# Rebalancing of the per-unit schedule across the DMA queue, GpSimd, ScalarE and VectorE: row order of transfers, row-gate scaling, gate order and row sums

A Trainium2 kernel in raw Bass, reviewed for correctness before it was run.

## The reference

~~~python
import numpy as np
import jax
import jax.numpy as jnp
def _softmax(x, axis=-1):
    return jax.nn.softmax(x, axis=axis)
def _gelu(x):
    return jax.nn.gelu(x, approximate=True)
def _silu(x):
    return jax.nn.silu(x)
def _sigmoid(x):
    return jax.nn.sigmoid(x)
def _layernorm(x, axis=-1, eps=1e-5):
    m = jnp.mean(x, axis=axis, keepdims=True)
    v = jnp.var(x, axis=axis, keepdims=True)
    return (x - m) / jnp.sqrt(v + eps)
def _scatter_add(tgt, idx, src, axis=0):
    return tgt.at[idx].add(src)
def _segment_sum(src, seg, n):
    return jax.ops.segment_sum(src, seg, n)
kernel_name = 'mk_conv_preact_d1_conv_nchw512_a931c7'
def setup_inputs(seed: int = 0):
    np.random.seed(seed)
    _w = jnp.asarray
    def _rec_inputs():
        import jax
        import jax.numpy as jnp
        _gk = jax.random.key(seed)
        x = -7.109e-05 + 0.9999 * jax.random.normal(jax.random.fold_in(_gk, 1), (8, 512, 128, 128), jnp.float32)
        return x
    x = _rec_inputs()
    def _L0_conv_setup():
        import jax, jax.numpy as jnp
        import numpy as np
        GROUPS = 32
        C = 512
        CG = C // GROUPS
        B, H, W = (8, 128, 128)
        EPS = 1e-05
        def _gn(x, w, b):
            m = jnp.mean(x, axis=(2, 3), keepdims=True)
            v = jnp.mean((x - m) ** 2, axis=(2, 3), keepdims=True)
            xn = (x - m) * jax.lax.rsqrt(v + EPS)
            return xn * w[None, :, None, None] + b[None, :, None, None]
        def _conv1x1(x, w, b):
            return jnp.einsum('nchw,oc->nohw', x, w) + b[None, :, None, None]
        key = jax.random.key(seed)
        ks = jax.random.split(key, 12)
        s = lambda k, shape: jax.random.normal(k, shape, dtype=jnp.float32) * 0.05
        return {'x': jax.random.normal(ks[0], (B, C, H, W), dtype=jnp.float32), 'w_cc': s(ks[1], (CG, 2 * CG)), 'b_cc': s(ks[2], (CG,)), 'gn1_w': jnp.ones((CG,), jnp.float32), 'gn1_b': jnp.zeros((CG,), jnp.float32), 'w_s1': s(ks[3], (CG, CG)), 'b_s1': s(ks[4], (CG,)), 'w_ph': s(ks[5], (CG, CG)), 'b_ph': s(ks[6], (CG,)), 'w_pw': s(ks[7], (CG, CG)), 'b_pw': s(ks[8], (CG,)), 'w_s3': s(ks[9], (CG, CG, 3, 3)), 'b_s3': s(ks[10], (CG,)), 'gn2_w': jnp.ones((CG,), jnp.float32), 'gn2_b': jnp.zeros((CG,), jnp.float32)}
    _L0_conv_all = _L0_conv_setup()
    _L0_conv_in = {k: v for k, v in _L0_conv_all.items() if k in ('w_cc', 'b_cc', 'gn1_w', 'gn1_b', 'w_s1', 'b_s1', 'w_ph', 'b_ph', 'w_pw', 'b_pw', 'w_s3', 'b_s3', 'gn2_w', 'gn2_b', )}
    del _L0_conv_all
    return {
        "x": x,
        "L0_conv_w_cc": _L0_conv_in["w_cc"],
        "L0_conv_b_cc": _L0_conv_in["b_cc"],
        "L0_conv_gn1_w": _L0_conv_in["gn1_w"],
        "L0_conv_gn1_b": _L0_conv_in["gn1_b"],
        "L0_conv_w_s1": _L0_conv_in["w_s1"],
        "L0_conv_b_s1": _L0_conv_in["b_s1"],
        "L0_conv_w_ph": _L0_conv_in["w_ph"],
        "L0_conv_b_ph": _L0_conv_in["b_ph"],
        "L0_conv_w_pw": _L0_conv_in["w_pw"],
        "L0_conv_b_pw": _L0_conv_in["b_pw"],
        "L0_conv_w_s3": _L0_conv_in["w_s3"],
        "L0_conv_b_s3": _L0_conv_in["b_s3"],
        "L0_conv_gn2_w": _L0_conv_in["gn2_w"],
        "L0_conv_gn2_b": _L0_conv_in["gn2_b"],
    }
def reference(x, L0_conv_w_cc, L0_conv_b_cc, L0_conv_gn1_w, L0_conv_gn1_b, L0_conv_w_s1, L0_conv_b_s1, L0_conv_w_ph, L0_conv_b_ph, L0_conv_w_pw, L0_conv_b_pw, L0_conv_w_s3, L0_conv_b_s3, L0_conv_gn2_w, L0_conv_gn2_b):
    import jax
    import jax.numpy as jnp
    def _L0_conv_ref(x, w_cc, b_cc, gn1_w, gn1_b, w_s1, b_s1, w_ph, b_ph, w_pw, b_pw, w_s3, b_s3, gn2_w, gn2_b):
        import jax, jax.numpy as jnp
        import numpy as np
        GROUPS = 32
        C = 512
        CG = C // GROUPS
        B, H, W = (8, 128, 128)
        EPS = 1e-05
        def _gn(x, w, b):
            m = jnp.mean(x, axis=(2, 3), keepdims=True)
            v = jnp.mean((x - m) ** 2, axis=(2, 3), keepdims=True)
            xn = (x - m) * jax.lax.rsqrt(v + EPS)
            return xn * w[None, :, None, None] + b[None, :, None, None]
        def _conv1x1(x, w, b):
            return jnp.einsum('nchw,oc->nohw', x, w) + b[None, :, None, None]
        b, c, h, w = x.shape
        gx = x.reshape(b * GROUPS, c // GROUPS, h, w)
        gap = jnp.mean(gx, axis=(2, 3), keepdims=True)
        gmp = jnp.max(gx, axis=(2, 3), keepdims=True)
        ch = _conv1x1(jnp.concatenate([gap, gmp], axis=1), w_cc, b_cc)
        channel_weight = jax.nn.sigmoid(_gn(ch, gn1_w, gn1_b))
        x_h = jnp.mean(gx, axis=3, keepdims=True)
        x_w = jnp.mean(gx, axis=2, keepdims=True).transpose(0, 1, 3, 2)
        hw = _conv1x1(jnp.concatenate([x_h, x_w], axis=2), w_s1, b_s1)
        xh, xw = (hw[:, :, :h], hw[:, :, h:])
        pos_h = jax.nn.sigmoid(_conv1x1(xh, w_ph, b_ph))
        pos_w = jax.nn.sigmoid(_conv1x1(xw.transpose(0, 1, 3, 2), w_pw, b_pw))
        sx = gx * pos_h * pos_w
        sx = jax.lax.conv_general_dilated(sx, w_s3, (1, 1), 'SAME', dimension_numbers=('NCHW', 'OIHW', 'NCHW')) + b_s3[None, :, None, None]
        spatial_weight = jax.nn.sigmoid(_gn(sx, gn2_w, gn2_b))
        out = gx * (channel_weight * spatial_weight)
        return out.reshape(b, c, h, w)
    def _gn(v, G=32, eps=1e-5):
        B_, C_, H_, W_ = v.shape
        g = v.reshape(B_, G, C_ // G, H_, W_)
        m = jnp.mean(g, axis=(2, 3, 4), keepdims=True)
        s = jnp.var(g, axis=(2, 3, 4), keepdims=True)
        return ((g - m) / jnp.sqrt(s + eps)).reshape(v.shape)
    def _ln_c(v, eps=1e-6):
        m = jnp.mean(v, axis=1, keepdims=True)
        s = jnp.var(v, axis=1, keepdims=True)
        return (v - m) / jnp.sqrt(s + eps)
    def _ln_t(v, eps=1e-5):
        m = jnp.mean(v, axis=-1, keepdims=True)
        s = jnp.var(v, axis=-1, keepdims=True)
        return (v - m) / jnp.sqrt(s + eps)
    def _to_tokens(v):
        B_, C_, H_, W_ = v.shape
        return v.reshape(B_, C_, H_ * W_).transpose(0, 2, 1)
    def _from_tokens(t, like):
        B_, C_, H_, W_ = like.shape
        return t.transpose(0, 2, 1).reshape(B_, C_, H_, W_)
    x = x + _L0_conv_ref(_gn(x), L0_conv_w_cc, L0_conv_b_cc, L0_conv_gn1_w, L0_conv_gn1_b, L0_conv_w_s1, L0_conv_b_s1, L0_conv_w_ph, L0_conv_b_ph, L0_conv_w_pw, L0_conv_b_pw, L0_conv_w_s3, L0_conv_b_s3, L0_conv_gn2_w, L0_conv_gn2_b)
    return x
_drawn_inputs = setup_inputs
def setup_inputs(seed=0):
    import zlib
    import numpy as np
    out = dict(_drawn_inputs(seed))
    spreads = {'L0_conv_gn1_w': (1.0, 0.2),
     'L0_conv_gn1_b': (0.0, 0.8),
     'L0_conv_gn2_w': (1.0, 0.6),
     'L0_conv_gn2_b': (0.0, 0.8)}
    factors = {'L0_conv_w_s1': 22.983,
     'L0_conv_b_s1': 8.0,
     'L0_conv_w_ph': 8.0,
     'L0_conv_b_ph': 8.0,
     'L0_conv_w_pw': 8.0,
     'L0_conv_b_pw': 8.0,
     'L0_conv_b_s3': 64.0}
    for name, (base, spread) in spreads.items():
        noise = np.random.default_rng([zlib.crc32(name.encode()), seed]).standard_normal(out[name].shape)
        drawn = base * np.exp(spread * noise) if base else spread * noise
        out[name] = jnp.asarray(drawn.astype(out[name].dtype))
    for name, factor in factors.items():
        out[name] = (out[name] * factor).astype(out[name].dtype)
    return out
~~~

## The kernel before

This version passed the check below.

~~~python
from contextlib import ExitStack
import concourse.bass as bass
from concourse import mybir
F32 = mybir.dt.float32
BF16 = mybir.dt.bfloat16
ALU = mybir.AluOpType
ACT = mybir.ActivationFunctionType
AX_X = mybir.AxisListType.X
P = 128
N, C, HT, W = 8, 512, 128, 128
CG = 16
RB = P // CG
NB = HT // RB
GROUPS = N * C // CG
PIX = HT * W
WP = W + 2
UNITS = GROUPS // 2
XS = 6
EPS = 1e-5
KW = 3
BB = 4
BANKS = NB // BB
PAIRS = RB // 2
QUAD = 2 * CG
ROW_TILE = P // 2
W_LOADS = 3
PER = XS
LATE = BANKS + 1 + 2 * RB
def conv_attention(nc, x, by_channel, same_channel, row_masks, out):
    x_g = x.rearrange("n (g c) (b r) w -> (n g) r c b w", c=CG, r=RB)
    out_g = out.rearrange("n (g c) (b r) w -> (n g) r c b w", c=CG, r=RB)
    with ExitStack() as ctx:
        def sb(name, shape, dt=F32):
            return ctx.enter_context(nc.sbuf_tensor(name, shape, dt))
        def psum(name, shape):
            return ctx.enter_context(nc.psum_tensor(name, shape, F32))
        def sem(name):
            return ctx.enter_context(nc.semaphore(name))
        xt = sb("xt", [P, XS, 2, NB, W])
        gated = sb("gated", [P, 2, 2, NB + 2, WP])
        sp_buf = sb("sp_buf", [P, 4, NB, W])
        junk = sb("junk", [P, 3, NB * W], BF16)
        weights = sb("weights", [P, by_channel.shape[1]])
        masks = sb("masks", [P, 3, RB])
        mask_pix = sb("mask_pix", [P, RB])
        W_conv = sb("W_conv", [P, KW, P])
        w_part = sb("w_part", [P, 2, KW, P])
        W_s1h = sb("W_s1h", [P, P])
        W_s1w = sb("W_s1w", [P, P])
        W_rows = sb("W_rows", [P, P])
        W_cols = sb("W_cols", [P, P])
        b_pos = sb("b_pos", [P, 2])
        W_ph = sb("W_ph", [P, P])
        W_pw = sb("W_pw", [P, P])
        W_gap = sb("W_gap", [P, P])
        W_gmp = sb("W_gmp", [P, P])
        W_gap_m = sb("W_gap_m", [P, P])
        W_ch_m = sb("W_ch_m", [P, P])
        M_all = sb("M_all", [P, P])
        M_chan = sb("M_chan", [P, P])
        S_chan = sb("S_chan", [P, P])
        sums = sb("sums", [P, 2, 2, NB])
        fold8 = sb("fold8", [P, 2, 8, W])
        fold4 = sb("fold4", [P, 2, 4, W])
        W_rows_m = sb("W_rows_m", [P, P])
        W_cols_m = sb("W_cols_m", [P, P])
        mx = sb("mx", [P, 2, 2])
        all_in = sb("all_in", [P, XS, 4])
        late_in = sb("late_in", [P, 2, LATE])
        early_in = sb("early_in", [P, 2, 1 + BANKS])
        gmx = sb("gmx", [P, 2, 2])
        negm = sb("negm", [P, XS, 2])
        var_e = sb("var_e", [P, 2, 4])
        rstd = sb("rstd", [P, XS, 4])
        gate_h = sb("gate_h", [P, 2, 2, NB])
        gate_hr = sb("gate_hr", [P, 2, 2, NB])
        gate_w = sb("gate_w", [P, 2, 2, W])
        ch = sb("ch", [P, 4, 2])
        cgate = sb("cgate", [P, 2, 2])
        kfac = sb("kfac", [P, XS, 2])
        consts = sb("consts", [P, 8])
        share2 = sb("share2", [P, 4, BANKS])
        negm2 = sb("negm2", [P, 4])
        var2_e = sb("var2_e", [P, 4])
        rstd2 = sb("rstd2", [P, 4])
        scale2 = sb("scale2", [P, 4])
        bias2 = sb("bias2", [P, 4])
        conv_ps = psum("conv_ps", [P, BANKS, BB, W])
        norm_ps = psum("norm_ps", [P, 512])
        pos_ps = psum("pos_ps", [P, 512])
        gn2_ps = psum("gn2_ps", [P, 512])
        cw_ps = psum("cw_ps", [P, 512])
        w_in = sem("w_in")
        w_dve = sem("w_dve")
        w_pe = sem("w_pe")
        w_pool = sem("w_pool")
        x_in = [[sem(f"x_in{s}{j}") for j in range(2)] for s in range(XS)]
        stored = [sem(f"stored{s}") for s in range(4)]
        sums_done = sem("sums_done")
        tot_done = sem("tot_done")
        mx_done = sem("mx_done")
        mxx_done = sem("mxx_done")
        all_mm = sem("all_mm")
        negm_done = sem("negm_done")
        sq_done = sem("sq_done")
        var_done = sem("var_done")
        rstd_done = sem("rstd_done")
        fold8_done = sem("fold8_done")
        fold4_done = sem("fold4_done")
        pos_mm = sem("pos_mm")
        gates_done = sem("gates_done")
        ghr_done = sem("ghr_done")
        gp_done = sem("gp_done")
        mod_done = sem("mod_done")
        conv_mm = sem("conv_mm")
        evac = sem("evac")
        bank_free = sem("bank_free")
        upper_mm = sem("upper_mm")
        upper_ready = sem("upper_ready")
        late_mm = sem("late_mm")
        early_mm = sem("early_mm")
        negm2_done = sem("negm2_done")
        sq2_done = sem("sq2_done")
        var2_done = sem("var2_done")
        rstd2_done = sem("rstd2_done")
        aff2 = sem("aff2")
        sig2 = sem("sig2")
        fin_a = sem("fin_a")
        final = sem("final")
        gmx_done = sem("gmx_done")
        ch_mm = sem("ch_mm")
        ch_var = sem("ch_var")
        ch_norm = sem("ch_norm")
        cgate_done = sem("cgate_done")
        kfac_done = sem("kfac_done")
        def row_partitions(r):
            at = QUAD * (r // 2) + r % 2
            return slice(at, QUAD * (r // 2 + 1), 2)
        def later(n, first):
            return not isinstance(n, int) or n >= first
        def real(u):
            return not isinstance(u, int) or 0 <= u < UNITS
        def turns(eng, body):
            first, last = 1, (UNITS - 4) // PER
            for t in range(1 - XS, first * PER):
                body(t, t % PER, t // PER)
            with eng.Fori(first, last) as turn:
                for q in range(PER):
                    body(turn * PER + q, q, turn)
            for t in range(last * PER, UNITS + 1):
                body(t, t % PER, t // PER)
        def loads(k, q, d):
            return 16 * RB * (k + (q + d) // XS + 1)
        ends = [0]
        for k in (2 * CG, KW * 3 * CG, CG, CG, CG, len(_VECS)):
            ends.append(ends[-1] + k)
        wcc_rep, wconv_rep, ws1_rep, wph_rep, wpw_rep, vec = [
            weights[:, i:e] for i, e in zip(ends[:-1], ends[1:])]
        wcc_rep = wcc_rep.rearrange("p (s o) -> p s o", s=2)
        wconv_rep = wconv_rep.rearrange("p (kw kh o) -> p kw kh o", kw=KW, kh=3)
        V = {n: vec[:, i:i + 1] for i, n in enumerate(_VECS)}
        LATE_MEAN2 = slice(0, BANKS)
        LATE_VAR2 = slice(BANKS, BANKS + 1)
        MAXIMA = slice(BANKS + 1, LATE)
        EARLY_VAR2 = slice(2, 3)
        EARLY_MEAN2 = slice(3, 3 + BANKS)
        def after_late(t):
            return t + 4
        block = ctx.enter_context(nc.Block())
        @block.sync
        def _(sp):
            sp.dma_start(weights[:, :], by_channel).then_inc(w_in, 16)
            sp.dma_start(S_chan[:, :], same_channel).then_inc(w_in, 16)
            sp.dma_start(masks[:], row_masks).then_inc(w_in, 16)
            def body(t, q, k):
                def group(rows, n):
                    size = CG * PIX
                    at = n * size if isinstance(n, int) else sp.snap(n * size)
                    first = rows[0, 0]
                    return [bass.AP(tensor=first.tensor, offset=at + r * W, ap=[list(d) for d in first.ap])
                            for r in range(RB)]
                def load(v, vs, j):
                    if real(v):
                        come = group(x_g, 2 * v + j)
                        if later(v, XS):
                            sp.wait_ge(final, 2 * (v - XS) + j + 1)
                        for r in range(RB):
                            sp.dma_start(xt[row_partitions(r), vs, j], come[r]).then_inc(x_in[vs][j], 16)
                def store(u, s, j):
                    if real(u):
                        g = 2 * (s % 2) + j
                        to = group(out_g, 2 * u + j)
                        sp.wait_ge(final, 2 * u + j + 1)
                        for r in range(RB):
                            sp.dma_start(to[r], sp_buf[row_partitions(r), g]).then_inc(stored[g], 16)
                store(t - 1, (q - 1) % XS, 0)
                store(t - 1, (q - 1) % XS, 1)
                load(t + XS - 1, (q + XS - 1) % XS, 0)
                load(t + XS - 1, (q + XS - 1) % XS, 1)
            turns(sp, body)
            for g in range(4):
                sp.wait_ge(stored[g], 16 * RB * (GROUPS // 4))
        @block.gpsimd
        def _(pool):
            nc.gpsimd.memset(M_all[:, :], 1.0 / (CG * PIX)).then_inc(w_pool, 1)
            nc.gpsimd.memset(consts[:, 0:4], -0.5).then_inc(w_pool, 1)
            nc.gpsimd.memset(consts[:, 4:8], EPS).then_inc(w_pool, 1)
            nc.gpsimd.memset(var_e[:], 1.0).then_inc(w_pool, 1)
            nc.gpsimd.memset(all_in[:], 0.0).then_inc(w_pool, 1)
            nc.gpsimd.memset(late_in[:], 0.0).then_inc(w_pool, 1)
            pool.wait_ge(w_pool, 6)
            pool.wait_ge(w_in, 16 * W_LOADS)
            def rstd2_power(u, s, j):
                g = 2 * (s % 2) + j
                n = 2 * u + j
                pool.wait_ge(var2_done, n + 1)
                if later(n, 4):
                    pool.wait_ge(aff2, 2 * (n - 3))
                nc.gpsimd.tensor_tensor(rstd2[:, g:g + 1], var2_e[:, g:g + 1], consts[:, 0:1],
                                        ALU.pow).then_inc(rstd2_done, 1)
            def gate_products(u, s, j):
                d = s % 2
                if j == 0:
                    pool.wait_ge(ghr_done, u + 1)
                    pool.wait_ge(gates_done, 4 * u + 4)
                if later(u, 2):
                    pool.wait_ge(conv_mm, 8 * (u - 2) + 4 * (j + 1))
                nc.gpsimd.tensor_tensor(gated[:, d, j, 1:1 + NB, 1:1 + W],
                                        gate_w[:, d, j].unsqueeze(1).to_broadcast([P, NB, W]),
                                        gate_hr[:, d, j].unsqueeze(2).to_broadcast([P, NB, W]),
                                        ALU.mult).then_inc(gp_done, 1)
            def rstd_power(u, s):
                if real(u):
                    pool.wait_ge(var_done, u + 1)
                if real(u - 1):
                    pool.wait_ge(ch_var, 6 * (u - 1) + 6)
                if later(u, XS):
                    pool.wait_ge(final, 2 * (u - XS) + 2)
                first = 0 if real(u) else 2
                nc.gpsimd.tensor_tensor(rstd[:, s, first:4], var_e[:, s % 2, first:4], consts[:, first:4],
                                        ALU.pow).then_inc(rstd_done, 1)
            def end_factor(u, s):
                pool.wait_ge(cgate_done, u + 1)
                if later(u, XS):
                    pool.wait_ge(final, 2 * (u - XS) + 2)
                nc.gpsimd.tensor_tensor(kfac[:, s], cgate[:, s % 2], rstd[:, s, 0:2], ALU.mult).then_inc(kfac_done, 1)
            def body(t, q, k):
                a, sa = t + 1, (q + 1) % XS
                b, sb_ = t - 1, (q - 1) % XS
                c, sc = t + 2, (q + 2) % XS
                if real(a):
                    gate_products(a, sa, 0)
                    gate_products(a, sa, 1)
                if real(b):
                    rstd2_power(b, sb_, 0)
                if real(t):
                    end_factor(t, q)
                if real(b):
                    rstd2_power(b, sb_, 1)
                if real(c) or real(a):
                    rstd_power(c, sc)
            turns(pool, body)
        @block.scalar
        def _(act):
            act.wait_ge(w_in, 16 * W_LOADS)
            act.wait_ge(w_pool, 6)
            def evacuate(u, s, n):
                j, k = n // BANKS, n % BANKS
                g = 2 * (s % 2) + j
                act.wait_ge(conv_mm, 8 * u + n + 1)
                if k == 0:
                    if later(u, 2):
                        act.wait_ge(stored[g], 8 * RB * (u - s % 2))
                sums2 = late_in[:, s % 2, k:k + 1] if j == 0 else early_in[:, s % 2, 1 + k:2 + k]
                nc.scalar.activation(sp_buf[:, g, k * BB:(k + 1) * BB], conv_ps[:, k], ACT.Identity,
                                     bias=V["b_s3"], accum_out=sums2).then_inc(evac, 1)
            def square2(u, s, j):
                g = 2 * (s % 2) + j
                n = 2 * u + j
                if j == 0:
                    act.wait_ge(late_mm, after_late(u))
                    sums2 = gn2_ps[:, LATE_MEAN2]
                else:
                    act.wait_ge(early_mm, u + 1)
                    sums2 = cw_ps[:, EARLY_MEAN2]
                if later(n, 4):
                    act.wait_ge(sig2, n - 3)
                nc.scalar.activation(share2[:, g], sums2, ACT.Copy, scale=-1.0,
                                     accum_out=negm2[:, g:g + 1]).then_inc(negm2_done, 1)
                act.wait_ge(negm2_done, n + 1)
                act.wait_ge(evac, BANKS * (n + 1))
                if later(n, 1):
                    act.wait_ge(sq2_done, n)
                squares = early_in[:, s % 2, 0:1] if j == 0 else late_in[:, (s + 1) % 2, BANKS:BANKS + 1]
                nc.scalar.activation(junk[:, 2], sp_buf[:, g].rearrange("p b w -> p (b w)"), ACT.Square,
                                     bias=negm2[:, g:g + 1], accum_out=squares).then_inc(sq2_done, 1)
            def variance2(u, s, j):
                g = 2 * (s % 2) + j
                n = 2 * u + j
                if j == 0:
                    act.wait_ge(early_mm, u + 1)
                    squares2 = cw_ps[:, EARLY_VAR2]
                else:
                    act.wait_ge(late_mm, after_late(u + 1))
                    squares2 = gn2_ps[:, LATE_VAR2]
                if later(n, 4):
                    act.wait_ge(rstd2_done, n - 3)
                nc.scalar.activation(var2_e[:, g:g + 1], squares2, ACT.Identity,
                                     bias=consts[:, 4:5]).then_inc(var2_done, 1)
            def spatial_gate(u, s, j):
                g = 2 * (s % 2) + j
                n = 2 * u + j
                act.wait_ge(rstd2_done, n + 1)
                if later(n, 4):
                    act.wait_ge(sig2, n - 3)
                nc.scalar.activation(scale2[:, g:g + 1], rstd2[:, g:g + 1], ACT.Copy,
                                     scale=V["gn2_w"]).then_inc(aff2, 1)
                act.wait_ge(aff2, 2 * n + 1)
                nc.scalar.activation(bias2[:, g:g + 1], negm2[:, g:g + 1], ACT.Identity,
                                     scale=scale2[:, g:g + 1], bias=V["gn2_b"]).then_inc(aff2, 1)
                act.wait_ge(aff2, 2 * n + 2)
                act.wait_ge(sq2_done, n + 1)
                flat = sp_buf[:, g].rearrange("p b w -> p (b w)")
                nc.scalar.activation(flat, flat, ACT.Sigmoid, scale=scale2[:, g:g + 1],
                                     bias=bias2[:, g:g + 1]).then_inc(sig2, 1)
            def square1(u, s, j, come):
                if j == 0:
                    act.wait_ge(negm_done, u + 1)
                act.wait_ge(x_in[s][j], come)
                if later(u, 1):
                    act.wait_ge(sq_done, 2 * u + j - 1)
                nc.scalar.activation(junk[:, j], xt[:, s, j].rearrange("p b w -> p (b w)"), ACT.Square,
                                     bias=negm[:, s, j:j + 1], accum_out=all_in[:, (s + 1) % XS, j:j + 1]).then_inc(sq_done, 1)
            def gates(u, s):
                d = s % 2
                pos = pos_ps[:, 0:2 * (NB + W)].rearrange("p (j n) -> p j n", j=2)
                act.wait_ge(pos_mm, u + 1)
                act.wait_ge(rstd_done, u + 1)
                for j in range(2):
                    nc.scalar.activation(gate_h[:, d, j], pos[:, j, 0:NB], ACT.Sigmoid,
                                         scale=rstd[:, s, j:j + 1], bias=b_pos[:, 0:1]).then_inc(gates_done, 1)
                if later(u, 2):
                    act.wait_ge(gp_done, 2 * (u - 1))
                for j in range(2):
                    nc.scalar.activation(gate_w[:, d, j], pos[:, j, NB:NB + W], ACT.Sigmoid,
                                         scale=rstd[:, s, j:j + 1], bias=b_pos[:, 1:2]).then_inc(gates_done, 1)
            def channel_variance(u, s):
                act.wait_ge(ch_mm, u + 1)
                if later(u, 1):
                    act.wait_ge(cgate_done, u)
                for j in range(2):
                    nc.scalar.activation(ch[:, 0, j:j + 1], cw_ps[:, j:j + 1], ACT.Identity,
                                         scale=rstd[:, s, j:j + 1], bias=V["b_cc"]).then_inc(ch_var, 1)
                for j in range(2):
                    act.wait_ge(ch_var, 6 * u + j + 1)
                    nc.scalar.activation(ch[:, 1, j:j + 1], ch[:, 0, j:j + 1], ACT.Identity, scale=-1.0,
                                         bias=ch[:, 0, j:j + 1]).then_inc(ch_var, 1)
                act.wait_ge(ch_var, 6 * u + 4)
                nc.scalar.activation(ch[:, 2], ch[:, 1], ACT.Square).then_inc(ch_var, 1)
                act.wait_ge(ch_var, 6 * u + 5)
                if later(u, 1):
                    act.wait_ge(rstd_done, u)
                nc.scalar.activation(var_e[:, (s + 1) % 2, 2:4], ch[:, 2], ACT.Identity,
                                     bias=consts[:, 4:5]).then_inc(ch_var, 1)
            def channel_gate(u, s):
                act.wait_ge(rstd_done, u + 2)
                for j in range(2):
                    nc.scalar.activation(ch[:, 3, j:j + 1], ch[:, 1, j:j + 1], ACT.Copy,
                                         scale=rstd[:, (s + 1) % XS, 2 + j:3 + j]).then_inc(ch_norm, 1)
                act.wait_ge(ch_norm, 2 * u + 2)
                if later(u, 2):
                    act.wait_ge(kfac_done, u - 1)
                nc.scalar.activation(cgate[:, s % 2], ch[:, 3], ACT.Sigmoid, scale=V["gn1_w"],
                                     bias=V["gn1_b"]).then_inc(cgate_done, 1)
            def body(t, q, k):
                a, sa = t + 1, (q + 1) % XS
                b, sb_ = t - 1, (q - 1) % XS
                c, sc = t + 2, (q + 2) % XS
                if real(b):
                    evacuate(b, sb_, 7)
                if real(a):
                    gates(a, sa)
                if real(t):
                    channel_gate(t, q)
                if real(c):
                    square1(c, sc, 0, loads(k, q, 2))
                if real(t):
                    evacuate(t, q, 0)
                if real(c):
                    square1(c, sc, 1, loads(k, q, 2))
                if real(t):
                    evacuate(t, q, 1)
                if real(b):
                    variance2(b, sb_, 0)
                    square2(b, sb_, 1)
                if real(t):
                    evacuate(t, q, 2)
                if real(b):
                    spatial_gate(b, sb_, 0)
                if real(t):
                    evacuate(t, q, 3)
                    evacuate(t, q, 4)
                if real(a):
                    channel_variance(a, sa)
                if real(t):
                    evacuate(t, q, 5)
                if real(b):
                    variance2(b, sb_, 1)
                if real(t):
                    square2(t, q, 0)
                if real(b):
                    spatial_gate(b, sb_, 1)
                if real(t):
                    evacuate(t, q, 6)
            turns(act, body)
        @block.vector
        def _(dve):
            made = [0]
            def link(ins):
                made[0] += 1
                ins.then_inc(w_dve, 1)
                dve.wait_ge(w_dve, made[0])
            dve.wait_ge(w_in, 16 * W_LOADS)
            def expand(dst, rep, mask):
                by_row = mask.rearrange("p (q t) -> p q t", t=2)
                for pair in range(PAIRS):
                    link(nc.vector.tensor_tensor(
                        dst[:, QUAD * pair:QUAD * (pair + 1)].rearrange("p (o t) -> p o t", t=2),
                        rep.unsqueeze(2).to_broadcast([P, CG, 2]),
                        by_row[:, pair].unsqueeze(1).to_broadcast([P, CG, 2]), ALU.mult))
            for kw in range(KW):
                expand(W_conv[:, kw], wconv_rep[:, kw, 1], masks[:, 1])
                for i, kh in enumerate((0, 2)):
                    expand(w_part[:, i, kw], wconv_rep[:, kw, kh], masks[:, kh])
                    link(nc.vector.tensor_tensor(W_conv[:, kw], W_conv[:, kw], w_part[:, i, kw], ALU.add))
            expand(W_s1h[:, :], ws1_rep[:, :], masks[:, 1])
            expand(W_ph[:, :], wph_rep[:, :], masks[:, 1])
            expand(W_pw[:, :], wpw_rep[:, :], masks[:, 1])
            expand(W_gmp[:, :], wcc_rep[:, 1], masks[:, 1])
            for dst, rep in ((W_s1w, ws1_rep[:, :]), (W_gap, wcc_rep[:, 0])):
                for pair in range(PAIRS):
                    link(nc.vector.tensor_scalar(
                        dst[:, QUAD * pair:QUAD * (pair + 1)].rearrange("p (o t) -> p o t", t=2),
                        rep.unsqueeze(2).to_broadcast([P, CG, 2]), 1.0 / RB, None, ALU.mult))
            link(nc.vector.tensor_tensor(W_ch_m[:, :], W_gap[:, :], W_gmp[:, :], ALU.add))
            link(nc.vector.tensor_scalar(W_gap_m[:, :], W_gap[:, :], 1.0 / (NB * W), None, ALU.mult))
            link(nc.vector.tensor_scalar(M_chan[:, :], S_chan[:, :], 1.0 / PIX, None, ALU.mult))
            link(nc.vector.tensor_scalar(mask_pix[:, :], masks[:, 1], float(PIX), None, ALU.mult))
            dve.wait_ge(w_pe, 1)
            link(nc.vector.tensor_copy(W_rows_m[:, :], pos_ps[:, 0:P]))
            link(nc.vector.tensor_copy(W_cols_m[:, :], pos_ps[:, P:2 * P]))
            link(nc.vector.tensor_scalar(W_rows[:, :], pos_ps[:, 0:P], 1.0 / W, None, ALU.mult))
            link(nc.vector.tensor_scalar(W_cols[:, :], pos_ps[:, P:2 * P], 1.0 / NB, None, ALU.mult))
            link(nc.vector.tensor_tensor(W_gap_m[:, :], W_gap_m[:, :], norm_ps[:, 0:P], ALU.subtract))
            link(nc.vector.tensor_tensor(b_pos[:, :], pos_ps[:, 2 * P:2 * P + 2], vec[:, 4:6], ALU.add))
            link(nc.vector.memset(gated[:].rearrange("p s j b w -> p (s j b w)"), 0.0))
            def gate_x(u, s, j):
                g = 2 * (s % 2) + j
                n = 2 * u + j
                flat = sp_buf[:, g].rearrange("p b w -> p (b w)")
                dve.wait_ge(sig2, n + 1)
                nc.vector.scalar_tensor_tensor(flat, xt[:, s, j].rearrange("p b w -> p (b w)"), negm[:, s, j:j + 1],
                                               flat, ALU.add, ALU.mult).then_inc(fin_a, 1)
            def add_x(u, s, j):
                g = 2 * (s % 2) + j
                n = 2 * u + j
                flat = sp_buf[:, g].rearrange("p b w -> p (b w)")
                dve.wait_ge(fin_a, n + 1)
                dve.wait_ge(kfac_done, u + 1)
                nc.vector.scalar_tensor_tensor(flat, flat, kfac[:, s, j:j + 1],
                                               xt[:, s, j].rearrange("p b w -> p (b w)"),
                                               ALU.mult, ALU.add).then_inc(final, 1)
            def fold_columns(u, s):
                if later(u, 1):
                    dve.wait_ge(fold4_done, u)
                nc.vector.tensor_tensor(fold8[:], xt[:, s, :, 0:8], xt[:, s, :, 8:16], ALU.add).then_inc(fold8_done, 1)
                dve.wait_ge(fold8_done, u + 1)
                if later(u, 1):
                    dve.wait_ge(pos_mm, u)
                nc.vector.tensor_tensor(fold4[:], fold8[:, :, 0:4], fold8[:, :, 4:8], ALU.add).then_inc(fold4_done, 1)
            def row_sums(u, s, j, come):
                dve.wait_ge(x_in[s][j], come)
                if later(u, 2):
                    dve.wait_ge(pos_mm, u - 1)
                nc.vector.tensor_reduce(sums[:, s % 2, j], xt[:, s, j], AX_X, ALU.add).then_inc(sums_done, 1)
            def totals(u, s):
                dve.wait_ge(sums_done, 2 * u + 2)
                if later(u, XS):
                    dve.wait_ge(ch_mm, u - XS + 1)
                nc.vector.tensor_reduce(all_in[:, s, 2:4], sums[:, s % 2], AX_X, ALU.add).then_inc(tot_done, 1)
            def maxima(u, s):
                if later(u, 1):
                    dve.wait_ge(mxx_done, u)
                nc.vector.tensor_reduce(mx[:, s % 2], xt[:, s].rearrange("p j b w -> p j (b w)"), AX_X,
                                        ALU.max).then_inc(mx_done, 1)
                dve.wait_ge(mx_done, u + 1)
                if later(u, 2):
                    dve.wait_ge(late_mm, after_late(u - 5))
                nc.vector.tensor_tensor(late_in[:, (s + 1) % 2, MAXIMA].rearrange("p (j r) -> p j r", j=2),
                                        mx[:, s % 2].unsqueeze(2).to_broadcast([P, 2, RB]),
                                        mask_pix[:, :].unsqueeze(1).to_broadcast([P, 2, RB]),
                                        ALU.mult).then_inc(mxx_done, 1)
            def channel_maxima(u, s):
                dve.wait_ge(late_mm, after_late(u - 3))
                if real(u - 4):
                    dve.wait_ge(var2_done, 2 * (u - 4) + 2)
                if real(u - 3):
                    dve.wait_ge(negm2_done, 2 * (u - 3) + 1)
                if later(u, 2):
                    dve.wait_ge(ch_mm, u - 1)
                nc.vector.tensor_reduce(gmx[:, s % 2], gn2_ps[:, MAXIMA].rearrange("p (j r) -> p j r", j=2),
                                        AX_X, ALU.max).then_inc(gmx_done, 1)
            def variance1(u, s):
                dve.wait_ge(all_mm, u + 2)
                if later(u, 2):
                    dve.wait_ge(rstd_done, u - 1)
                nc.vector.tensor_scalar(var_e[:, s % 2, 0:2], norm_ps[:, 0:2], EPS, None, ALU.add).then_inc(var_done, 1)
            def mean1(u, s):
                dve.wait_ge(all_mm, u + 1)
                if later(u, XS):
                    dve.wait_ge(final, 2 * (u - XS) + 2)
                nc.vector.tensor_scalar(negm[:, s], norm_ps[:, 2:4], -1.0, None, ALU.mult).then_inc(negm_done, 1)
            def scaled_row_gate(u, s):
                dve.wait_ge(gates_done, 4 * u + 4)
                dve.wait_ge(rstd_done, u + 1)
                if later(u, 2):
                    dve.wait_ge(gp_done, 2 * (u - 1))
                nc.vector.tensor_tensor(gate_hr[:, s % 2], gate_h[:, s % 2],
                                        rstd[:, s, 0:2].unsqueeze(2).to_broadcast([P, 2, NB]),
                                        ALU.mult).then_inc(ghr_done, 1)
            def modulate(u, s, j):
                dve.wait_ge(gp_done, 2 * u + j + 1)
                inner = gated[:, s % 2, j, 1:1 + NB, 1:1 + W]
                nc.vector.scalar_tensor_tensor(inner, xt[:, s, j], negm[:, s, j:j + 1], inner,
                                               ALU.add, ALU.mult).then_inc(mod_done, 1)
            def body(t, q, k):
                a, sa = t + 1, (q + 1) % XS
                b, sb_ = t - 1, (q - 1) % XS
                c, sc = t + 2, (q + 2) % XS
                e, se = t + 3, (q + 3) % XS
                if real(e):
                    row_sums(e, se, 0, loads(k, q, 3))
                if real(a):
                    scaled_row_gate(a, sa)
                if real(e):
                    row_sums(e, se, 1, loads(k, q, 3))
                    totals(e, se)
                if real(c):
                    channel_maxima(c, sc)
                if real(e):
                    maxima(e, se)
                if real(a):
                    modulate(a, sa, 0)
                    modulate(a, sa, 1)
                if real(b):
                    gate_x(b, sb_, 0)
                    add_x(b, sb_, 0)
                if real(c):
                    variance1(c, sc)
                if real(e):
                    mean1(e, se)
                    fold_columns(e, se)
                if real(b):
                    gate_x(b, sb_, 1)
                    add_x(b, sb_, 1)
            turns(dve, body)
        @block.tensor
        def _(pe):
            pe.wait_ge(w_dve, 70)
            pe.wait_ge(w_pool, 6)
            nc.tensor.matmul(norm_ps[:, 0:P], M_all[:, :], W_ch_m[:, :], start=True, stop=True)
            nc.tensor.matmul(pos_ps[:, 0:P], W_s1h[:, :], W_ph[:, :], start=True, stop=True)
            nc.tensor.matmul(pos_ps[:, P:2 * P], W_s1w[:, :], W_pw[:, :], start=True, stop=True)
            nc.tensor.matmul(pos_ps[:, 2 * P:2 * P + 1], W_ph[:, :], V["b_s1"], start=True, stop=True)
            nc.tensor.matmul(pos_ps[:, 2 * P + 1:2 * P + 2], W_pw[:, :], V["b_s1"], start=True,
                             stop=True).then_inc(w_pe, 1)
            pe.wait_ge(w_dve, 77)
            pos = pos_ps[:, 0:2 * (NB + W)].rearrange("p (j n) -> p j n", j=2)
            def mm(ps, lhsT, rhs, start=True, stop=True):
                return nc.tensor.matmul(ps, lhsT, rhs, start=start, stop=stop)
            def body(t, q, k):
                a, sa = t + 1, (q + 1) % XS
                b, sb_ = t - 1, (q - 1) % XS
                c, sc = t + 2, (q + 2) % XS
                dc = sc % 2
                e, se = t + 3, (q + 3) % XS
                def all_channels():
                    if real(c) or real(e):
                        if real(e):
                            pe.wait_ge(tot_done, e + 1)
                        if real(c):
                            pe.wait_ge(sq_done, 2 * c + 2)
                            pe.wait_ge(negm_done, c + 1)
                            if later(c, 1):
                                pe.wait_ge(var_done, c)
                        mm(norm_ps[:, 0:4], M_all[:, :], all_in[:, se]).then_inc(all_mm, 1)
                def late():
                    if real(t):
                        pe.wait_ge(evac, 8 * t + BANKS)
                    if real(b):
                        pe.wait_ge(sq2_done, 2 * b + 2)
                        pe.wait_ge(negm2_done, 2 * b + 2)
                    if real(b - 1):
                        pe.wait_ge(var2_done, 2 * b)
                    if real(e):
                        pe.wait_ge(mxx_done, e + 1)
                    if real(c):
                        pe.wait_ge(gmx_done, c + 1)
                    if real(t) or real(b) or real(e):
                        mm(gn2_ps[:, 0:LATE], M_chan[:, :], late_in[:, q % 2]).then_inc(late_mm, 1)
                def early():
                    if real(b):
                        pe.wait_ge(sq2_done, 2 * b + 1)
                        pe.wait_ge(evac, 8 * b + 8)
                        if later(b, 1):
                            pe.wait_ge(var2_done, 2 * b - 1)
                            pe.wait_ge(negm2_done, 2 * b)
                        mm(cw_ps[:, 2:3 + BANKS], M_chan[:, :], early_in[:, sb_ % 2]).then_inc(early_mm, 1)
                def positions():
                    if real(c):
                        pe.wait_ge(sums_done, 2 * c + 2)
                        pe.wait_ge(fold4_done, c + 1)
                        pe.wait_ge(negm_done, c + 1)
                        if later(c, 1):
                            pe.wait_ge(gates_done, 4 * c)
                        shift = negm[:, sc].unsqueeze(2)
                        mm(pos[:, :, 0:NB], W_rows[:, :], sums[:, dc], stop=False)
                        mm(pos[:, :, 0:NB], W_rows_m[:, :], shift.to_broadcast([P, 2, NB]), start=False)
                        for i in range(4):
                            mm(pos[:, :, NB:NB + W], W_cols[:, :], fold4[:, :, i], start=i == 0, stop=False)
                        mm(pos[:, :, NB:NB + W], W_cols_m[:, :], shift.to_broadcast([P, 2, W]),
                           start=False).then_inc(pos_mm, 1)
                def channel():
                    if real(a):
                        pe.wait_ge(gmx_done, a + 1)
                        pe.wait_ge(tot_done, a + 1)
                        if later(a, 1):
                            pe.wait_ge(ch_var, 6 * (a - 1) + 2)
                        if real(b - 1):
                            pe.wait_ge(negm2_done, 2 * b)
                        mm(cw_ps[:, 0:2], W_gap_m[:, :], all_in[:, sa, 2:4], stop=False)
                        mm(cw_ps[:, 0:2], W_gmp[:, :], gmx[:, sa % 2], start=False).then_inc(ch_mm, 1)
                def tiles(u, d, n, half, kw, start):
                    j, k = n // BANKS, n % BANKS
                    for o in range(PAIRS):
                        band = 1 + BB * k
                        if half == 1 and o == 0:
                            band -= 1
                        if half == 0 and o == PAIRS - 1:
                            band += 1
                        rows = slice(ROW_TILE * half, ROW_TILE * (half + 1))
                        cols = slice(QUAD * o, QUAD * (o + 1))
                        ins = mm(conv_ps[cols, k], W_conv[rows, kw, cols],
                                 gated[rows, d, j, band:band + BB, kw:kw + W], start=start and kw == 0,
                                 stop=not start and kw == KW - 1)
                    return ins
                def slot(n, first=0, last=KW):
                    if real(t) and first == 0:
                        if n % BANKS == 0:
                            pe.wait_ge(mod_done, 2 * t + n // BANKS + 1)
                        if later(8 * t + n, BANKS):
                            pe.wait_ge(evac, 8 * t + n - BANKS + 1)
                        pe.sem_inc(bank_free, 1)
                    for kw in range(first, last):
                        if real(t):
                            ins = tiles(t, q % 2, n, 0, kw, True)
                            if kw == KW - 1:
                                ins.then_inc(upper_mm, 1)
                        if real(t) if n > 0 else real(b):
                            if kw == 0:
                                pe.wait_ge(upper_mm, 8 * t + n)
                                pe.sem_inc(upper_ready, 1)
                            if n > 0:
                                ins = tiles(t, q % 2, n - 1, 1, kw, False)
                            else:
                                ins = tiles(b, sb_ % 2, 7, 1, kw, False)
                            if kw == KW - 1:
                                ins.then_inc(conv_mm, 1)
                slot(0)
                slot(1)
                slot(2)
                channel()
                early()
                for n in range(3, 7):
                    slot(n)
                late()
                all_channels()
                positions()
                slot(7)
            turns(pe, body)
_VECS = ["b_cc", "gn1_w", "gn1_b", "b_s1", "b_ph", "b_pw", "b_s3", "gn2_w", "gn2_b"]
def kernel(**inputs):
    import numpy as np
    import concourse.bacc as bacc
    from concourse.bass_utils import run_bass_kernel_spmd
    def get(name):
        return np.asarray(inputs["L0_conv_" + name])
    p = np.arange(P)
    c, r = p % QUAD // 2, 2 * (p // QUAD) + p % 2
    o = np.arange(RB)
    same_channel = (c[:, None] == c[None, :]).astype(np.float32)
    row_masks = np.stack([o[None, :] == (r[:, None] + 1 - kh) % RB for kh in range(3)], 1).astype(np.float32)
    wconv = get("w_s3").transpose(1, 3, 2, 0).reshape(CG, KW * 3 * CG)
    arrays = {
        "x": np.asarray(inputs["x"]),
        "by_channel": np.concatenate([get("w_cc").reshape(CG, 2, CG).transpose(2, 1, 0).reshape(CG, 2 * CG),
                                      wconv, get("w_s1"), get("w_ph").T, get("w_pw").T,
                                      np.stack([get(n) for n in _VECS], 1)], 1)[c],
        "same_channel": same_channel,
        "row_masks": row_masks.reshape(P, 3 * RB),
    }
    arrays = {f"in_{n}": np.ascontiguousarray(a) for n, a in arrays.items()}
    nc = bacc.Bacc("TRN2", target_bir_lowering=False, num_devices=1)
    t = {n[3:]: nc.dram_tensor(n, a.shape, mybir.dt.from_np(a.dtype), kind="ExternalInput").ap()
         for n, a in arrays.items()}
    out = nc.dram_tensor("out_0", (N, C, HT, W), F32, kind="ExternalOutput").ap()
    conv_attention(nc, t["x"], t["by_channel"], t["same_channel"], t["row_masks"], out)
    res = run_bass_kernel_spmd(nc, [arrays], core_ids=[0])
    return res.results[0]["out_0"]
~~~

## The change

The change takes load off VectorE and smooths the hand-offs between engines. The row-gate scaling moves to GpSimd, next to the gate products that consume it. The two row-sum reductions of a unit become one instruction over both groups, so `sums_done` counts once per unit. ScalarE computes the position gates before the last evacuation of the previous unit, GpSimd issues `end_factor` between the two gate products, and the DMAs interleave rows of the lower and upper partition halves.

~~~diff
--- before.py
+++ after.py
@@ -135,8 +135,9 @@
         kfac_done = sem("kfac_done")
         def row_partitions(r):
             at = QUAD * (r // 2) + r % 2
             return slice(at, QUAD * (r // 2 + 1), 2)
+        ROW_ORDER = [r + half for r in range(RB // 2) for half in (0, RB // 2)]
         def later(n, first):
             return not isinstance(n, int) or n >= first
         def real(u):
             return not isinstance(u, int) or 0 <= u < UNITS
@@ -183,16 +184,16 @@
                     if real(v):
                         come = group(x_g, 2 * v + j)
                         if later(v, XS):
                             sp.wait_ge(final, 2 * (v - XS) + j + 1)
-                        for r in range(RB):
+                        for r in ROW_ORDER:
                             sp.dma_start(xt[row_partitions(r), vs, j], come[r]).then_inc(x_in[vs][j], 16)
                 def store(u, s, j):
                     if real(u):
                         g = 2 * (s % 2) + j
                         to = group(out_g, 2 * u + j)
                         sp.wait_ge(final, 2 * u + j + 1)
-                        for r in range(RB):
+                        for r in ROW_ORDER:
                             sp.dma_start(to[r], sp_buf[row_partitions(r), g]).then_inc(stored[g], 16)
                 store(t - 1, (q - 1) % XS, 0)
                 store(t - 1, (q - 1) % XS, 1)
                 load(t + XS - 1, (q + XS - 1) % XS, 0)
@@ -217,13 +218,19 @@
                 if later(n, 4):
                     pool.wait_ge(aff2, 2 * (n - 3))
                 nc.gpsimd.tensor_tensor(rstd2[:, g:g + 1], var2_e[:, g:g + 1], consts[:, 0:1],
                                         ALU.pow).then_inc(rstd2_done, 1)
+            def scaled_row_gate(u, s):
+                pool.wait_ge(gates_done, 4 * u + 4)
+                if later(u, 2):
+                    pool.wait_ge(gp_done, 2 * (u - 1))
+                nc.gpsimd.tensor_tensor(gate_hr[:, s % 2], gate_h[:, s % 2],
+                                        rstd[:, s, 0:2].unsqueeze(2).to_broadcast([P, 2, NB]),
+                                        ALU.mult).then_inc(ghr_done, 1)
             def gate_products(u, s, j):
                 d = s % 2
                 if j == 0:
                     pool.wait_ge(ghr_done, u + 1)
-                    pool.wait_ge(gates_done, 4 * u + 4)
                 if later(u, 2):
                     pool.wait_ge(conv_mm, 8 * (u - 2) + 4 * (j + 1))
                 nc.gpsimd.tensor_tensor(gated[:, d, j, 1:1 + NB, 1:1 + W],
                                         gate_w[:, d, j].unsqueeze(1).to_broadcast([P, NB, W]),
@@ -248,14 +255,16 @@
                 a, sa = t + 1, (q + 1) % XS
                 b, sb_ = t - 1, (q - 1) % XS
                 c, sc = t + 2, (q + 2) % XS
                 if real(a):
+                    scaled_row_gate(a, sa)
                     gate_products(a, sa, 0)
+                if real(t):
+                    end_factor(t, q)
+                if real(a):
                     gate_products(a, sa, 1)
                 if real(b):
                     rstd2_power(b, sb_, 0)
-                if real(t):
-                    end_factor(t, q)
                 if real(b):
                     rstd2_power(b, sb_, 1)
                 if real(c) or real(a):
                     rstd_power(c, sc)
@@ -375,12 +384,12 @@
             def body(t, q, k):
                 a, sa = t + 1, (q + 1) % XS
                 b, sb_ = t - 1, (q - 1) % XS
                 c, sc = t + 2, (q + 2) % XS
-                if real(b):
-                    evacuate(b, sb_, 7)
                 if real(a):
                     gates(a, sa)
+                if real(b):
+                    evacuate(b, sb_, 7)
                 if real(t):
                     channel_gate(t, q)
                 if real(c):
                     square1(c, sc, 0, loads(k, q, 2))
@@ -477,15 +486,18 @@
                 dve.wait_ge(fold8_done, u + 1)
                 if later(u, 1):
                     dve.wait_ge(pos_mm, u)
                 nc.vector.tensor_tensor(fold4[:], fold8[:, :, 0:4], fold8[:, :, 4:8], ALU.add).then_inc(fold4_done, 1)
-            def row_sums(u, s, j, come):
-                dve.wait_ge(x_in[s][j], come)
+            def row_sums(u, s, come):
+                for j in range(2):
+                    dve.wait_ge(x_in[s][j], come)
                 if later(u, 2):
                     dve.wait_ge(pos_mm, u - 1)
-                nc.vector.tensor_reduce(sums[:, s % 2, j], xt[:, s, j], AX_X, ALU.add).then_inc(sums_done, 1)
+                nc.vector.tensor_reduce(sums[:, s % 2].rearrange("p j b -> p (j b)"),
+                                        xt[:, s].rearrange("p j b w -> p (j b) w"), AX_X,
+                                        ALU.add).then_inc(sums_done, 1)
             def totals(u, s):
-                dve.wait_ge(sums_done, 2 * u + 2)
+                dve.wait_ge(sums_done, u + 1)
                 if later(u, XS):
                     dve.wait_ge(ch_mm, u - XS + 1)
                 nc.vector.tensor_reduce(all_in[:, s, 2:4], sums[:, s % 2], AX_X, ALU.add).then_inc(tot_done, 1)
             def maxima(u, s):
@@ -519,16 +531,8 @@
                 dve.wait_ge(all_mm, u + 1)
                 if later(u, XS):
                     dve.wait_ge(final, 2 * (u - XS) + 2)
                 nc.vector.tensor_scalar(negm[:, s], norm_ps[:, 2:4], -1.0, None, ALU.mult).then_inc(negm_done, 1)
-            def scaled_row_gate(u, s):
-                dve.wait_ge(gates_done, 4 * u + 4)
-                dve.wait_ge(rstd_done, u + 1)
-                if later(u, 2):
-                    dve.wait_ge(gp_done, 2 * (u - 1))
-                nc.vector.tensor_tensor(gate_hr[:, s % 2], gate_h[:, s % 2],
-                                        rstd[:, s, 0:2].unsqueeze(2).to_broadcast([P, 2, NB]),
-                                        ALU.mult).then_inc(ghr_done, 1)
             def modulate(u, s, j):
                 dve.wait_ge(gp_done, 2 * u + j + 1)
                 inner = gated[:, s % 2, j, 1:1 + NB, 1:1 + W]
                 nc.vector.scalar_tensor_tensor(inner, xt[:, s, j], negm[:, s, j:j + 1], inner,
@@ -538,14 +542,9 @@
                 b, sb_ = t - 1, (q - 1) % XS
                 c, sc = t + 2, (q + 2) % XS
                 e, se = t + 3, (q + 3) % XS
                 if real(e):
-                    row_sums(e, se, 0, loads(k, q, 3))
-                if real(a):
-                    scaled_row_gate(a, sa)
-                if real(e):
-                    row_sums(e, se, 1, loads(k, q, 3))
-                    totals(e, se)
+                    row_sums(e, se, loads(k, q, 3))
                 if real(c):
                     channel_maxima(c, sc)
                 if real(e):
                     maxima(e, se)
@@ -617,9 +616,9 @@
                             pe.wait_ge(negm2_done, 2 * b)
                         mm(cw_ps[:, 2:3 + BANKS], M_chan[:, :], early_in[:, sb_ % 2]).then_inc(early_mm, 1)
                 def positions():
                     if real(c):
-                        pe.wait_ge(sums_done, 2 * c + 2)
+                        pe.wait_ge(sums_done, c + 1)
                         pe.wait_ge(fold4_done, c + 1)
                         pe.wait_ge(negm_done, c + 1)
                         if later(c, 1):
                             pe.wait_ge(gates_done, 4 * c)
~~~

## The check

The check is the build for the chip, then a run in the instruction-level simulator with its race detector on. The run must end, and the outputs must be finite and agree with the reference within bounds. The ways it can end:

A. it passes
B. a data race: two accesses to the same memory (SBUF, PSUM or DRAM) that nothing orders, a PSUM bank conflict among them
C. a semaphore race: a wait that different increments can meet, or an increment or clear that is not ordered with a wait and can change what the wait sees
D. deadlock or hang: instructions wait on each other for ever, whether the build finds the cycle, the simulator stops, or the run times out
E. NaN or inf turns up in an output or on the way
F. wrong values: finite, but they differ from the reference by more than the check allows
G. a read of memory that was never written or still holds another tile's data, or an access out of bounds
H. the build refuses the kernel: no space, an operand or instruction that the hardware rules do not allow, or a check of the builder such as low-precision accumulation
I. the chip stops the program with an error

## The review, before the run

**Increments against waits, semaphore by semaphore (most risk).**

`sums_done` was incremented twice per unit and is now incremented once. Its two waits are rewritten to match: `dve.wait_ge(sums_done, u + 1)` in `totals` and `pe.wait_ge(sums_done, c + 1)` in `positions`. These counts agree.

`tot_done` does not hold up. Its only increment is in `totals`, at `nc.vector.tensor_reduce(all_in[:, s, 2:4], ...).then_inc(tot_done, 1)`. The old VectorE body called `totals(e, se)` right after the second `row_sums`. The new body has `row_sums(e, se, loads(k, q, 3))`, then `channel_maxima`, `maxima`, the modulates, `gate_x`/`add_x`, `variance1`, `mean1` and `fold_columns`. No hunk adds the call back. `totals` is still defined and edited, but nothing calls it, so `tot_done` stays 0.

TensorE still waits on it twice: `pe.wait_ge(tot_done, e + 1)` in `all_channels` and `pe.wait_ge(tot_done, a + 1)` in `channel`.

**Trace from the first trip.** `turns` starts at t = -5, and unit 0 first appears as e at t = -3.
- SP has loaded unit 0 at t = -5. The wait value is `loads(-1, 3, 3)` = 16·8·(-1+1+1) = 128, which eight DMAs of 16 meet.
- VectorE runs `row_sums(0)` and `maxima(0)`, then `mean1(0)` waits for `all_mm` >= 1.
- TensorE at t = -3 skips the slots, `channel` and `early`. It runs `late` after `mxx_done` >= 1, then waits in `all_channels` for `tot_done` >= 1, which never comes.
- `all_mm` is produced only after that wait, so VectorE stays in `mean1(0)`.
- ScalarE at t = -2 waits in `square1` for `negm_done` >= 1, which `mean1` should give.
- GpSimd waits in `rstd_power(0)` for `var_done` >= 1.
- SP goes on loading up to unit 5, then waits at t = 1 for `final` >= 1.

All five streams stand still before any output is stored.

**Could something else be reported first?** The prefix that runs is setup, loads, one merged reduction, maxima and one `late` matmul.
- The merged reduction waits for both `x_in[s][j]`. `sums[:, s % 2]` and `xt[:, s]` are contiguous over (j b), so both rearranges are legal.
- `ROW_ORDER` is 0,4,1,5,2,6,3,7, each row once, so DMA counts stay at 128 per slot and the views are unchanged.
- `late_in` is zeroed before the `late` matmul, and TensorE waits for `w_pool` >= 6.
- `all_in[:, s, 2:4]` would hold the memset's zeros, but the matmul that reads it is never reached.

**Rest of the change, supposing the call were present.**
- `scaled_row_gate` on GpSimd drops its `rstd_done` wait. GpSimd's wait on `gates_done` >= 4u+4 covers it, since ScalarE's `gates` waited for `rstd_done` >= u+1.
- `gate_hr` goes from GpSimd to GpSimd with `pool.wait_ge(ghr_done, u + 1)` between. Its reuse is held by `gp_done` >= 2(u-1).
- `gate_h` reuse: GpSimd passes its `ghr_done` wait for unit u-2 before it issues `rstd_power(u)`, which `gates(u)` waits for.
- `gates(a)` ahead of `evacuate(b, 7)`: `pos_mm`, `rstd_done` and `gp_done` >= 2t all come from trip t-1 work. That work needs evacuations ScalarE has already issued, so there is no cycle.
- `end_factor(t)` earlier needs `cgate_done` >= t+1, from `channel_gate(t)` in the same ScalarE trip. That follows `gates(t+1)`, which does not need this trip's products.

The place that deserves least trust is the head of the VectorE body, where the `totals` call is missing.

Chances: A 2%, B 1%, C 1%, D 93%, E 0.5%, F 1%, G 0.5%, H 1%, I 0%.

Forecast: D.

## The result

The version deadlocked.

~~~text
DeadlockException: Deadlock detected!
simulate(): machine quiescent with 16 timeline(s) still parked — deadlock:
  core 0 I-152: parked on SemWait { wait: SyncWait { sync_type: semaphore, id: 150, ant_name: Some("final"), wait_mode: sem_ge_imm, wait_value: Some(1), wait_reg: None }, receive_overhead_ns: 0 }
  core 0 I-1637: parked on SemWait { wait: SyncWait { sync_type: semaphore, id: 127, ant_name: Some("var_done"), wait_mode: sem_ge_imm, wait_value: Some(1), wait_reg: None }, receive_overhead_ns: 35 }
  core 0 I-1639: parked on DeviceAcquire { device: Engine { engine: Pool, component: WAIT_STAGE }, role: OTHER, parts: DeviceParts { mask: 65535, mode: 0 } }
  core 0 I-1641: parked on DeviceAcquire { device: Engine { engine: Pool, component: WAIT_STAGE }, role: OTHER, parts: DeviceParts { mask: 65535, mode: 0 } }
  core 0 I-1642: parked on DeviceAcquire { device: Engine { engine: Pool, component: WAIT_STAGE }, role: OTHER, parts: DeviceParts { mask: 65535, mode: 0 } }
  core 0 I-1644: parked on DeviceAcquire { device: Engine { engine: Pool, component: WAIT_STAGE }, role: OTHER, parts: DeviceParts { mask: 65535, mode: 0 } }
  core 0 I-2268: parked on SemWait { wait: SyncWait { sync_type: semaphore, id: 125, ant_name: Some("negm_done"), wait_mode: sem_ge_imm, wait_value: Some(1), wait_reg: None }, receive_overhead_ns: 4 }
  core 0 I-4540: parked on SemWait { wait: SyncWait { sync_type: semaphore, id: 124, ant_name: Some("all_mm"), wait_mode: sem_ge_imm, wait_value: Some(1), wait_reg: None }, receive_overhead_ns: 7 }
  core 0 I-4541: parked on DeviceAcquire { device: Engine { engine: DVE, component: WAIT_STAGE }, role: OTHER, parts: DeviceParts { mask: 65535, mode: 0 } }
  core 0 I-4543: parked on DeviceAcquire { device: Engine { engine: DVE, component: WAIT_STAGE }, role: OTHER, parts: DeviceParts { mask: 65535, mode: 0 } }
  core 0 I-4545: parked on DeviceAcquire { device: Engine { engine: DVE, component: WAIT_STAGE }, role: OTHER, parts: DeviceParts { mask: 65535, mode: 0 } }
  core 0 I-5399: parked on DeviceAcquire { device: Engine { engine: PE, component: WAIT_STAGE }, role: OTHER, parts: DeviceParts { mask: 65535, mode: 0 } }
  core 0 I-5399: parked on SemWait { wait: SyncWait { sync_type: semaphore, id: 121, ant_name: Some("tot_done"), wait_mode: sem_ge_imm, wait_value: Some(1), wait_reg: None }, receive_overhead_ns: 29 }
  core 0 I-5401: parked on DeviceAcquire { device: Engine { engine: PE, component: WAIT_STAGE }, role: OTHER, parts: DeviceParts { mask: 65535, mode: 0 } }
  The program has branches, so an instruction said to be still to come may never run.
[cut]
~~~

## The repair

A later version passed the same check. Against the failing version:

~~~diff
--- before.py
+++ after.py
@@ -544,6 +544,7 @@
                 e, se = t + 3, (q + 3) % XS
                 if real(e):
                     row_sums(e, se, loads(k, q, 3))
+                    totals(e, se)
                 if real(c):
                     channel_maxima(c, sc)
                 if real(e):
~~~

## Why

**The fault.** The change rewrote the head of the VectorE body. The old version called `row_sums(e, se, 0, ...)`, `scaled_row_gate(a, sa)`, `row_sums(e, se, 1, ...)` and then `totals(e, se)`. The new version keeps one line, `row_sums(e, se, loads(k, q, 3))`.

The function `totals` is still defined, and its own wait was even adapted to `dve.wait_ge(sums_done, u + 1)`. Nothing calls it any more. It holds the kernel's only `.then_inc(tot_done, 1)`, so `tot_done` stays at 0. TensorE still waits on it in `all_channels` and in `channel`.

**The order of events.** The trips start at t = -5, and unit 0 is first `e` at t = -3.

- VectorE at t = -3 runs `row_sums` and `maxima` for unit 0 and goes on to `mean1`, which waits for `all_mm` >= 1.
- TensorE at t = -3 has no real tile for its slots, `channel` or `early`. It runs the `late` matmul after `mxx_done`, then reaches `pe.wait_ge(tot_done, e + 1)`, which is `tot_done` >= 1. The increment of `all_mm` is on the matmul after that wait.
- ScalarE at t = -2 waits in `square1` for `negm_done` >= 1. Its increment is in `mean1`, where VectorE is already held.
- GpSimd at t = -2 waits in `rstd_power` for `var_done` >= 1. `variance1` for unit 0 runs in VectorE's next trip, so it is never reached.
- SP loads units 0 to 5, then at t = 1 the first `store` waits for `final` >= 1.

The lines shown hold exactly these five semaphore waits, each with wait value 1: `tot_done`, `all_mm`, `negm_done`, `var_done` and `final`. Other printed lines are parked on `DeviceAcquire` of an engine's `WAIT_STAGE`, which fits work queued behind a held instruction.

This is not a ring of engines holding one another. TensorE waits for an increment that no instruction in the program makes, and the other four wait in a chain that ends at TensorE.

**The repair.** One line, `totals(e, se)`, comes back after `row_sums(e, se, loads(k, q, 3))`. It is the whole repair. VectorE now increments `tot_done` once per unit before it reaches `mean1`, so TensorE can issue the matmul that raises `all_mm`. Inside `totals`, `sums_done` >= u + 1 matches the merged `row_sums`, which increments once per unit.

It is a cure. `totals` also writes `all_in[:, s, 2:4]`, the per-partition sums that the `norm_ps` and `cw_ps` matmuls read. Deleting the two `tot_done` waits instead would have let those matmuls read the zeros of the memset as sums (not run).

The rest of the change had nothing to do with the hang. `ROW_ORDER`, the move of `scaled_row_gate` to GpSimd, the earlier `end_factor`, `gates` before `evacuate(b, sb_, 7)` and the merged reduction all stand unaltered in the version that passed.

The printed list is cut: 16 timelines are announced and 14 lines are shown. The missing ones are not needed for this explanation. Whether any of the rescheduling saves time is not shown.

## On a chip

The kernel would hang on a chip too, because by the code no instruction increments `tot_done` and TensorE cannot pass its wait. The Trainium skill's page "Debugging Trainium Hangs" names unsatisfiable semaphore waits as a cause of hangs and describes an execute that outlives its limit being reported as `NRT_TIMEOUT` or as status 1204. No chip run is shown.

## The review in hindsight

The review was right in letter and cause. The deciding step was to ask, for each semaphore the changed functions touch, which line increments it and whether that line is still reached. That gave "`totals` is still defined and edited, but nothing calls it, so `tot_done` stays 0".

It then traced t = -3 on TensorE and VectorE and named the wait at which each of the five streams would stop. The tool printed those same five semaphores, all with wait value 1. It also held the rest of the change to be sound, and the repaired version passed with all of it in place.

One small flaw: it says of `pos_mm`, `rstd_done` and `gp_done` >= 2t that they "all come from trip t-1 work". For `gates(t+1)` the first two do, but `gp_done` >= 2t needs the products of units up to t-1, which GpSimd issues by trip t-2. The slip is harmless, since the wait is met earlier than stated.

## What to carry to other kernels

When calls in an engine's body are merged or moved to another engine, list every semaphore incremented by the functions involved and check that each still has a reached increment for every wait that remains. A function that is still defined, or even edited, is no evidence that it runs, so look for its call in the body. In a deadlock report, follow the chain of semaphore waits back to the one whose increment is not held behind another wait. If no instruction makes that increment at all, restore the producer, since the data it wrote is likely missing as well.
